# A change to a kernel

A Trainium2 kernel in raw Bass. Each change is traced through the code before it is run; then its result is given, and at the end why.

## The inputs

From the reference program:

~~~python
kernel_name = 'mk_gnn_preln_d1_gnn_r8_89997f'
_drawn_inputs = setup_inputs
def setup_inputs(seed: int=0):
    np.random.seed(seed)
    _w = jnp.asarray
    def _rec_inputs():
        import jax
        import jax.numpy as jnp
        _gk = jax.random.key(seed)
        x = -0.0009044 + 1 * jax.random.normal(jax.random.fold_in(_gk, 1), (12500, 32), jnp.float32)
        _s = jax.random.randint(jax.random.fold_in(_gk, 2), (200000,), 0, 12500, jnp.int32)
        _d = jax.random.randint(jax.random.fold_in(_gk, 3), (200000,), 0, 12500, jnp.int32)
        _loop = jnp.arange(12500, dtype=jnp.int32)
        src = jnp.concatenate([_s, _d, _loop])
        dst = jnp.concatenate([_d, _s, _loop])
        _o = jnp.argsort(dst, stable=True)
        src = src[_o]
        dst = dst[_o]
        edge_attr_32 = 0.000196303 + 1.00016 * jax.random.normal(jax.random.fold_in(_gk, 11), (412500, 32), jnp.float32)
        return (x, src, dst, edge_attr_32)
    x, src, dst, edge_attr_32 = _rec_inputs()
    def _L0_gnn_setup():
        import jax, jax.numpy as jnp
        import numpy as np
        N_NODES = 6250
        N_EDGES = 100000
        X_DIM = 32
        E_DIM = 32
        HID = 64
        OUT = 32
        key = jax.random.key(seed)
        ks = jax.random.split(key, 6)
        x = jax.random.normal(ks[0], (N_NODES, X_DIM), dtype=jnp.float32)
        edge_index = jax.random.randint(ks[1], (2, N_EDGES), 0, N_NODES, dtype=jnp.int64)
        edge_attr = jax.random.normal(ks[2], (N_EDGES, E_DIM), dtype=jnp.float32)
        in_dim = 2 * X_DIM + E_DIM
        W1 = jax.random.normal(ks[3], (in_dim, HID), dtype=jnp.float32) * (1.0 / np.sqrt(in_dim))
        b1 = jnp.zeros((HID,), dtype=jnp.float32)
        W2 = jax.random.normal(ks[4], (HID, OUT), dtype=jnp.float32) * (1.0 / np.sqrt(HID))
        b2 = jnp.zeros((OUT,), dtype=jnp.float32)
        return {'x': x, 'edge_index': edge_index, 'edge_attr': edge_attr, 'W1': W1, 'b1': b1, 'W2': W2, 'b2': b2}
    _L0_gnn_all = _L0_gnn_setup()
    _L0_gnn_in = {k: v for k, v in _L0_gnn_all.items() if k in ('W1', 'b1', 'W2', 'b2')}
    del _L0_gnn_all
    return {'x': x, 'src': src, 'dst': dst, 'edge_attr_32': edge_attr_32, 'L0_gnn_W1': _L0_gnn_in['W1'], 'L0_gnn_b1': _L0_gnn_in['b1'], 'L0_gnn_W2': _L0_gnn_in['W2'], 'L0_gnn_b2': _L0_gnn_in['b2']}
def setup_inputs(seed=0):
    import zlib
    import numpy as np
    out = dict(_drawn_inputs(seed))
    spreads = {'L0_gnn_b1': (0.0, 0.1), 'L0_gnn_b2': (0.0, 0.1)}
    factors = {}
    for name, (base, spread) in spreads.items():
        noise = np.random.default_rng([zlib.crc32(name.encode()), seed]).standard_normal(out[name].shape)
        drawn = base * np.exp(spread * noise) if base else spread * noise
        out[name] = jnp.asarray(drawn.astype(out[name].dtype))
    for name, factor in factors.items():
        out[name] = (out[name] * factor).astype(out[name].dtype)
    return out
~~~

## The kernel

This version passes the check below. Parts that the changes do not touch are left out, as marked.

~~~python
from contextlib import ExitStack
# ... lines 2 to 7 stand in the diff
ALU = mybir.AluOpType
ACT = mybir.ActivationFunctionType
AX = mybir.AxisListType
P = 128
Q = 4
COLS = 8
CE = P * COLS
RING = 8
# ... lines 16 to 21 stand in the diff
EPS = 1e-5
def gnn_layer(nc, x, src, dst, edge_attr, W1, b1, W2, b2, out):
    N, D = x.shape
    E = src.shape[0]
    HID = W1.shape[1]
    C = -(-E // CE)
    LAST = E - CE
    T = -(-N // P)
    TAIL = N - (T - 1) * P
# ... lines 31 to 36 stand in the diff
    assert FULLP < P
    h_dram = nc.dram_tensor("h_rows", (N, D), F32, kind="Internal").ap()
    term_dram = nc.dram_tensor("term_rows", (NP_ROWS, HID), F32, kind="Internal").ap()
# ... lines 40 to 45 stand in the diff
    with ctx:
        def sb(name, shape, dt=F32):
            return ctx.enter_context(nc.sbuf_tensor(name, shape, dt))
        def pb(name, shape=(P, 4 * P)):
            return ctx.enter_context(nc.psum_tensor(name, list(shape), F32))
        def sem(name):
# ... lines 52 to 59 stand in the diff
        idx_ring = sb("idx_ring", [P, RING, COLS], I32)
        loc_ring = sb("loc_ring", [P, RING, ANY], BF16)
        keep_ring = sb("keep_ring", [P, RING, 2 * P], BF16)
        end_ring = sb("end_ring", [P, RING, COLS], BF16)
        term_ring = sb("term_ring", [P, RING, P])
        edge_hot = sb("edge_hot", [P, 2, 2, 2 * P])
        end_hot = sb("end_hot", [P, 2, COLS, WIN])
        feat_t = sb("feat_t", [P, 2, 4 * P])
# ... lines 68 to 81 stand in the diff
        b1_col = sb("b1_col", [P, 1])
        b2_col = sb("b2_col", [P, 1])
        wrong = sb("wrong", [P, NB + 2])
        places = sb("places", [P, 2, NB])
        worst = sb("worst", [P, 1])
        flag_f = sb("flag_f", [1, 1])
        flag = sb("flag", [1, 1], I32)
        any_idx = sb("any_idx", [P, 2, Q], I32)
        mean = sb("mean", [P, T])
        var = sb("var", [P, T])
# ... lines 92 to 97 stand in the diff
        term_stage = best[:, 0:T * HID].rearrange("p (t k) -> p t k", k=HID)
# ... lines 99 to 105 stand in the diff
        ps_val = pb("ps_val")
        ps_biased = pb("ps_biased")
# ... lines 108 to 110 left out
        ps_spare = pb("ps_spare")
        val_sums = ps_val[:, 0:2 * P]
        biased = ps_biased[:, 0:2 * P]
# ... lines 114 to 119 stand in the diff
        PIECES = [(0, FULLP // 16 * 16), (FULLP // 16 * 16, FULLP)]
        s_names = """const_ready root_ready blocks_ready attr_set w_in row_pad pads dst_in firsts_in x_win_in
# ... lines 122 to 127 stand in the diff
            any_in any_gather_begun any_turned any_t_ready any_hid_sum any_hid_ready
            any_val_sum any_val_ready any_begun any_zero any_done any_all_done"""
        S = {n: sem(n) for n in s_names.split()}
        s_gather = [sem(f"gathered{r}") for r in range(RING)]
# ... lines 132 to 137 stand in the diff
        s_staged_out = [sem(f"stage_out{n}") for n in range(2)]
        s_ht_turned, s_ht_out, s_term_made, s_term_out = (
            [sem(f"{n}{par}") for par in range(2)]
# ... lines 141 to 143 left out
        part = Q * -(-TG // 4)
        h_parts = [(a, min(a + part, T)) for a in range(0, T, part)]
        out_parts = [(a, min(a + OUT_PART, T)) for a in range(0, T, OUT_PART)]
# ... lines 147 to 153 stand in the diff
        def later(i, n):
            return not known(i) or n > 0
        def steps(eng, step, after={}):
            for v in range(PRE):
                step(0, v)
                if v in after:
                    after[v]()
# ... lines 161 to 166 stand in the diff
            any_step(E // ANY, E - ANY)
        def even_dmas(dma, dram, tile, to_dram, t0, t1, done):
# ... lines 169 to 178 left out
        def win_dmas(dma, dram, tile, to_dram, t0, t1, done):
            full = min(t1, T - 1)
            d = dram[t0 * P:full * P, :].rearrange("(t p) d -> p t d", p=P)
            s_ = tile[:, t0:full, :]
            (dma(d, s_) if to_dram else dma(s_, d)).then_inc(done, 16)
            if t1 == T:
                d = dram[(T - 1) * P:N, :]
                s_ = tile[0:TAIL, T - 1, :]
                (dma(d, s_) if to_dram else dma(s_, d)).then_inc(done, 16)
# ... lines 188 to 205 left out
        def _(sp):
            for n, (a, z) in enumerate(halves):
                even_dmas(sp.dma_start, x, x_even, False, a, z, s_x[n])
            sp.dma_start(x_even[FULLP:FULLP + 1, REST:T, :],
                         x[0:T - REST, :].rearrange("(p t) d -> p t d", p=1)).then_inc(s_x[1], 16)
            def load_idx(at, slot):
                sp.dma_start(idx_ring[:, slot, :].rearrange("p (b q) -> p b q", b=2),
# ... lines 213 to 218 stand in the diff
                             loc_dram[bass.ds(s, 1), :].rearrange("a (r e) -> (a r) e", r=2).unsqueeze(1)
                             .broadcast_to([2, WIN, ANY])).then_inc(s_aux[slot], 16)
                for b in range(2):
                    sp.dma_start(term_ring[HID * b:HID * b + HID, slot, HID * b:HID * b + HID],
                                 term_dram[bass.ds(first, WIN), :]).then_inc(s_aux[slot], 16)
                sp.dma_start(keep_ring[:, slot, :],
                             keep_dram[bass.ds(s, 1), :].rearrange("a (q c) -> (a q) c", q=Q).unsqueeze(1)
                             .broadcast_to([Q, D, 2 * P])).then_inc(s_aux[slot], 16)
                sp.dma_start(end_ring[:, slot, :], end_dram[bass.ds(s, 1), :].rearrange("a (p k) -> (a p) k", p=P)
# ... lines 228 to 242 stand in the diff
            sp.dma_start(firsts[:, C - 1:C],
                         dst[LAST:LAST + 1].rearrange("(a c) -> a c", a=1)).then_inc(S["firsts_in"], 16)
            for n, (a, z) in enumerate(halves):
# ... lines 246 to 252 stand in the diff
                r = rows_of(b)
                sp.wait_ge(S["keep_staged"], b + 1)
                sp.dma_start(keep_dram[b * P:b * P + r, :],
                             keep_stage[0:r, b % 2, :, :].rearrange("p q c -> p (q c)")).then_inc(s_staged_out[b % 2], 16)
                sp.wait_ge(S["end_staged"], b + 1)
# ... lines 258 to 264 stand in the diff
                sp.wait_ge(s_term_out[0], (groups + 1) // 2)
# ... lines 266 to 273 stand in the diff
                sp.wait_ge(s_staged_out[n], 48 * ((NB + 1 - n) // 2))
            sp.wait_ge(S["term_stored"], 16 * (1 + len(h_parts)))
            for s in range(RING - LAG):
                load_aux(s, s)
            def step(s, slot, at):
                sp.wait_ge(S["feat_turned"], s - (RING - 1))
                load_idx(at, slot)
# ... lines 281 to 298 stand in the diff
                def any_step(c, at):
                    sp.wait_ge(S["any_done"], c + 1)
                    sp.dma_start(feat[:, 0, 0:Q, D:2 * D],
# ... lines 302 to 314 left out
        def _(pool):
            nc.gpsimd.memset(ident[:], 0.0).then_inc(S["const_ready"], 1)
            pool.wait_ge(S["const_ready"], 1)
            nc.gpsimd.affine_select(out=ident[:], in_=ident[:], compare_op=ALU.not_equal, fill=1.0, base=0,
# ... lines 319 to 324 stand in the diff
                    k = HID * a + D * z
                    pool.dma_start(w1_blk[k:k + D, HID * a:HID * a + HID], W1[row:row + D, :]).then_inc(S["w_in"], 16)
                pool.dma_start(w2_blk[HID * a:HID * a + HID, D * a:D * a + D], W2).then_inc(S["w_in"], 16)
# ... lines 328 to 333 stand in the diff
            def step(i, v):
                slot = v % RING
# ... lines 336 to 345 stand in the diff
                def any_step(c, at):
# ... lines 347 to 356 left out
        def _(pe):
            pe.wait_ge(S["const_ready"], 2)
            pe.wait_ge(S["w_in"], 16 * NBD)
            def turn_h(g):
                for n, (a, z) in enumerate(h_parts):
                    if a == Q * g:
                        pe.wait_ge(s_hwin[n], 32 if z == T else 16)
# ... lines 364 to 369 left out
            for g in range(TG):
# ... lines 371 to 373 left out
                pe.matmul(ps_made[g % 2][:, 2 * P:4 * P], turned_h[g % 2][:, g // 2 % 2, :],
                          w1_dst[:].rearrange("p t k -> p (t k)"), start=True, stop=True
                          ).then_inc(s_term_made[g % 2], 1)
                if g + 2 < TG:
# ... lines 378 to 384 stand in the diff
                for c in range(4):
                    to = 2 * P * (c % 2) + P * (c // 2)
                    mm = pe.transpose(ps_feat[:, to:to + P],
                                      feat[:, slot, 2 * c:2 * c + 2, :].rearrange("p a k -> p (a k)"), ident[:])
                mm.then_inc(S["feat_turned"], 1)
            def first_layer(i, v):
                slot, two = v % RING, v % 2
                pe.wait_ge(S["feat_t_ready"], i * RING + v + 1)
# ... lines 393 to 398 stand in the diff
                          start=False, stop=True, skip_group_check=True).then_inc(S["hid_sum"], 1)
            def second_layer(i, v):
# ... lines 401 to 404 left out
                for r in range(2):
                    mm = pe.matmul(val_sums[HID * r:HID * r + HID, :], w2_blk[:],
                                   hidden[:, two, r, :, :].rearrange("p b n -> p (b n)"), start=True, stop=True,
                                   skip_group_check=True)
                mm.then_inc(S["val_sum"], 1)
            def turn_ends(i, v):
# ... lines 411 to 414 left out
                for b in range(2):
                    mm = pe.transpose(ps_ends[:, P * b:P * b + P], running[:, two, b, :], ident[:])
                mm.then_inc(S["ends_turned"], 1)
            def pick_ends(i, v):
# ... lines 419 to 423 left out
                for b in range(2):
                    mm = pe.matmul(ps_pick, ends[:, two, b, :],
# ... lines 426 to 447 stand in the diff
            pick_ends(0, C - 2)
            turn_ends(0, C - 1)
            pick_ends(0, C - 1)
            pe.wait_ge(S["flag_ready"], 1)
            with pe.If(pe.value_load(flag[0:1, 0:1], min_val=0, max_val=1)):
                def any_step(c, at):
# ... lines 454 to 458 left out
                    pe.transpose(ps_ends[:, 0:P], ends[:, 0, 0, :], ident[:]).then_inc(S["any_turned"], 1)
                    pe.wait_ge(S["any_t_ready"], c * 2 + 2)
                    for k in range(2):
                        pe.matmul(ps_hid[:, P * k:P * k + P], w1_blk[:], feat_t[:, 0, P * k:P * k + P],
                                  start=True, stop=False, skip_group_check=True)
                        mm = pe.matmul(ps_hid[:, P * k:P * k + P],
# ... lines 465 to 468 left out
                    for k in range(2):
                        mm = pe.matmul(val_sums[HID * k:HID * k + HID, 0:P], w2_blk[:],
# ... lines 471 to 475 left out
            for g in range(TG):
# ... lines 477 to 479 left out
                for t in range(Q * g, min(Q * g + Q, T)):
                    mm = pe.transpose(bank[:, P * (t % Q):P * (t % Q) + P], best[:, P * t:P * t + P], ident[:])
                mm.then_inc(S["fin_turned"], 1)
        @block.scalar
        def _(act):
# ... lines 485 to 503 left out
            for b in range(NB):
# ... lines 505 to 507 left out
                for half in range(2):
                    mm = nc.scalar.activation(
                        loc_stage[0:r, b % 2, :].rearrange("r (a c b p) -> r b p c a", a=2, b=2, c=2)[:, half, :, :, :],
                        dst_rows[0:r, b, ANY * half:ANY * half + ANY].rearrange("r (p c a) -> r p c a", c=2, a=2),
# ... lines 512 to 517 stand in the diff
                load_attr((v + AHEAD) * CE, v % AHEAD)
            def rectify(i, v):
# ... lines 520 to 526 left out
            def take_features(i, v, at):
                act.wait_ge(S["feat_turned"], i * RING + v + 1)
                nc.scalar.copy(feat_t[:, v % 2, :], ps_feat[:]).then_inc(S["feat_t_ready"], 1)
# ... lines 530 to 539 left out
            def step(i, v, at):
# ... lines 541 to 552 left out
            turns = (C - lead) // RING - 2
# ... lines 554 to 566 left out
            with act.If(act.value_load(flag[0:1, 0:1], min_val=0, max_val=1)):
                def any_step(c, at):
                    act.wait_ge(S["any_turned"], c + 1)
                    nc.scalar.copy(feat_t[:, 0, 0:2 * P], ps_feat[:, 0:2 * P]).then_inc(S["any_t_ready"], 1)
                    nc.scalar.copy(running[:, 0, 0, :], ps_ends[:, 0:P]).then_inc(S["any_t_ready"], 1)
# ... lines 572 to 579 left out
        def _(dve):
            nc.vector.memset(root_first[:], 1.0).then_inc(S["root_ready"], 1)
            nc.vector.memset(w1_blk[:], 0.0).then_inc(S["blocks_ready"], 1)
# ... lines 583 to 591 stand in the diff
            n = 0
            for i, (a, z) in enumerate(halves):
                dve.wait_ge(s_x[i], PER_HALF[i] + 16 * i)
                nc.vector.reduce_sum(mean[0:NPART, a:z], x_even[0:NPART, a:z, :], AX.X).then_inc(S["norm_step"], 1)
                dve.wait_ge(S["norm_step"], n + 1)
                nc.vector.tensor_scalar(mean[0:NPART, a:z], mean[0:NPART, a:z], 1.0 / D, None,
                                        ALU.mult).then_inc(S["norm_step"], 1)
                dve.wait_ge(S["norm_step"], n + 2)
                nc.vector.tensor_tensor(cent[0:NPART, a:z, :], x_even[0:NPART, a:z, :],
                                        mean[0:NPART, a:z].unsqueeze(2).broadcast_to([NPART, z - a, D]),
                                        ALU.subtract).then_inc(S["cent_done"], 1)
# ... lines 603 to 608 left out
            nc.vector.tensor_scalar(var[0:NPART, :], var[0:NPART, :], 1.0 / D, EPS, ALU.mult,
                                    ALU.add).then_inc(S["var_ready"], 1)
# ... lines 611 to 613 left out
            for a, z in halves:
                nc.vector.scalar_tensor_tensor(out=h_even[0:NPART, a:z, :], in0=cent[0:NPART, a:z, :],
# ... lines 616 to 621 stand in the diff
            nc.vector.tensor_scalar(base[:, 1, :], base[:, 0, :], -1.0, None, ALU.mult).then_inc(S["base_step"], 1)
            nc.vector.tensor_scalar(base[:, 2, :], base[:, 0, :], 1.0, None, ALU.subtract).then_inc(S["base_step"], 1)
            for n in range(2):
                nc.vector.memset(is_end[n][:, CE - Q:CE], 1.0).then_inc(S["stage_pad"], 1)
            dve.wait_ge(S["base_step"], 3)
            dve.wait_ge(S["stage_pad"], 2)
            for b in range(NB):
# ... lines 629 to 645 left out
                for half in range(2):
                    lo = ANY * half
                    mm = nc.vector.scalar_tensor_tensor(
# ... lines 649 to 652 left out
                mm.then_inc(S["end_staged"], 1)
            nc.vector.tensor_reduce(places[:, 0, :], dst_rows[:, :, 0:Q], AX.X, ALU.min).then_inc(S["check_step"], 1)
# ... lines 655 to 657 left out
            nc.vector.tensor_tensor(places[:, 0, :], base[:, 0, :], places[:, 0, :],
                                    ALU.subtract).then_inc(S["check_step"], 1)
            nc.vector.tensor_tensor(places[:, 1, :], places[:, 1, :], base[:, 0, :],
                                    ALU.subtract).then_inc(S["check_step"], 1)
            dve.wait_ge(S["check_step"], 4)
            nc.vector.tensor_scalar(places[:, 1, :], places[:, 1, :], WIN - 1.0, None,
                                    ALU.subtract).then_inc(S["check_step"], 1)
            dve.wait_ge(S["check_step"], 5)
# ... lines 666 to 678 stand in the diff
                                             keep_ring[:, v % RING, :], biased, 0.0, ALU.mult,
                                             ALU.max).then_inc(S["run_ready"], 1)
            def place_edges(i, v):
# ... lines 682 to 684 left out
                nc.vector.tensor_scalar(edge_hot[:, v % 2, :, :].rearrange("p b c -> p (b c)"),
                                        loc_ring[:, v % RING, :], place[:, 0:1], None,
                                        ALU.is_equal).then_inc(S["edge_hot_ready"], 1)
            def place_ends(i, v):
                if later(i, v - 1):
                    dve.wait_ge(S["pick_ready"], i * RING + v - 1)
                nc.vector.tensor_tensor(end_hot[:, v % 2, :, :], iota_view,
                                        end_ring[:, v % RING, :].unsqueeze(2).broadcast_to([P, COLS, WIN]),
                                        ALU.is_equal).then_inc(S["end_hot_ready"], 1)
            def keep_best(i, v):
                at = dve.value_load(firsts[0:1, bass.ds(i * RING + v, 1)], min_val=0, max_val=N - 1)
# ... lines 696 to 699 left out
                    dve.wait_ge(S["best_zero"], 1)
                for q in range(Q):
# ... lines 702 to 715 stand in the diff
            def check():
                dve.wait_ge(S["flag_turned"], 1)
# ... lines 718 to 724 stand in the diff
            place_ends(0, C - 1)
            keep_best(0, C - 2)
            scan(0, C - 1)
            keep_best(0, C - 1)
            dve.wait_ge(S["best_done"], C)
            dve.wait_ge(S["flag_ready"], 1)
            with dve.If(dve.value_load(flag[0:1, 0:1], min_val=0, max_val=1)):
                nc.vector.memset(best[:], 0.0).then_inc(S["any_zero"], 1)
                dve.wait_ge(S["any_zero"], 1)
                dve.sem_inc(S["any_done"], 1)
                def any_step(c, at_):
# ... lines 736 to 738 left out
                    with dve.Fori(0, P) as p:
                        for q in range(Q):
                            at = dve.value_load(any_dst[0:1, bass.ds(p * Q + q, 1)], min_val=0, max_val=N - 1)
# ... lines 742 to 747 left out
            dve.wait_ge(S["x_win_in"], 32)
            n = 0
            for i, (a, z) in enumerate(out_parts):
# ... lines 751 to 758 left out
                nc.vector.tensor_tensor(result[:, a:z, :], result[:, a:z, :], h_win[:, a:z, :],
                                        ALU.max).then_inc(S["fin_step"], 1)
# ... lines 761 to 769 stand in the diff
    import numpy as np
# ... lines 771 to 784 left out
~~~

## The check

Each version is built for the chip and then run in the instruction-level simulator with its race detector on. The run must end, and the outputs must be finite and agree with the reference within bounds. A version can fail by a data race, a semaphore race, a deadlock, NaN or inf, wrong values, a read of memory that it has not written, or a refusal by the build. The simulator fills memory that was never written with NaN and refuses most reads of bytes that still belong to an earlier tile. The race detector takes semaphore waits and drains, with what follows from them, as order. Queue order serves between TensorE's matmuls and transposes, except in the row-tile case below; on another engine it does not order a compute instruction's write after an earlier compute instruction's read, whatever the distance. It also counts as data races, when nothing orders them, two engines on one PSUM bank and 32-partition quadrant, reads included; two matmuls from different row tiles of one tiling mode into one bank and quadrant; and two Pool instructions in which different Q7 cores both read or both write the same 16 partitions, the cores being counted from each operand's start partition. A wait on an engine's compute instruction covers its earlier compute instructions. Most reads of SBUF or PSUM bytes last written under another tensor's name are refused, padding included.

## Change 1, to the kernel above

~~~diff
--- before.py
+++ after.py
@@ -2,6 +2,8 @@
 import concourse.bass as bass
 from concourse import mybir
 F32 = mybir.dt.float32
+F32R = mybir.dt.float32r
+F16 = mybir.dt.float16
 BF16 = mybir.dt.bfloat16
 I32 = mybir.dt.int32
 U32 = mybir.dt.uint32
@@ -16,6 +18,9 @@
 PRE = 3
 LAG = 2
 AHEAD = 4
+MIX = P
+GROUP = 8
+KEYS = 4
 WIN = 64
 ANY = P * Q
 OUT_PART = 28
@@ -31,6 +36,10 @@
     TG = -(-T // Q)
     NB = -(-C // P)
     NP_ROWS = T * P + WIN
+    BATCHES = (C - PRE) // 2
+    CLASSES = -(-T // GROUP)
+    ONE_TILE = T - GROUP * (CLASSES - 1) <= Q
+    assert ONE_TILE
     assert D == 32 and HID == 64 and W2.shape[1] == D and (C - PRE) % RING == 0
     FULLP = N // T
     REST = N - FULLP * T
@@ -40,6 +49,7 @@
     loc_dram = nc.dram_tensor("loc_rows", (C, CE), BF16, kind="Internal").ap()
     keep_dram = nc.dram_tensor("keep_rows", (C, CE), BF16, kind="Internal").ap()
     end_dram = nc.dram_tensor("end_rows", (C, CE), BF16, kind="Internal").ap()
+    key_dram = nc.dram_tensor("key_rows", (PRE + 2 * BATCHES + 2, 2 * MIX), F16, kind="Internal").ap()
     def rows_of(b):
         return min(P, C - b * P)
     ctx = ExitStack()
@@ -52,8 +62,10 @@
             return ctx.enter_context(nc.semaphore(name))
         best = sb("best", [P, NP_ROWS])
         h_win = sb("h_win", [P, Q * TG, D])
-        x_even = sb("x_even", [P, T, D])
-        dst_rows = sb("dst_rows", [P, NB, CE], I32)
+        hot = sb("hot", [P, CLASSES, 2 * MIX], F32R)
+        table = [sb(f"table{n}", [P, Q * TG, D], F32R) for n in range(2)]
+        masked = sb("masked", [P, 2, 2 * MIX])
+        key_ring = sb("key_ring", [P, KEYS, 2, 2, MIX], F16)
         firsts = sb("firsts", [1, C], I32)
         feat = sb("feat", [P, RING, COLS, 2 * D])
         attr_ring = sb("attr_ring", [P, AHEAD, COLS * D])
@@ -68,14 +80,15 @@
         hidden = sb("hidden", [P, 2, 2, 2, P])
         running = sb("running", [P, 2, 2, P])
         ends = sb("ends", [P, 2, 2, P])
-        loc_stage = sb("loc_stage", [P, 2, CE], BF16)
-        keep_stage = sb("keep_stage", [P, 2, Q, 2 * P], BF16)
-        end_stage = sb("end_stage", [P, 2, CE], BF16)
         zeros = sb("zeros", [WIN, HID])
         ident = sb("ident", [P, P])
         iota_i = sb("iota_i", [P, WIN], I32)
         place_i = sb("place_i", [P, 1], I32)
         place = sb("place", [P, 1])
+        class_i = sb("class_i", [P, CLASSES], I32)
+        class_at = sb("class_at", [P, CLASSES])
+        group_at = sb("group_at", [P, 2])
+        w1_rep = sb("w1_rep", [P, HID])
         w1_blk = sb("w1_blk", [P, P])
         w1_dst = sb("w1_dst", [P, Q, HID])
         w2_blk = sb("w2_blk", [P, 2 * D])
@@ -92,6 +105,20 @@
         rstd = sb("rstd", [P, T])
         base = sb("base", [P, 3, NB])
         root_first = sb("root_first", [P, 1])
+        x_even = h_win[:, 0:T, :]
+        x_win = feat[:].rearrange("p r c k -> p (r c k)")[:, 0:T * D].rearrange("p (t d) -> p t d", d=D)
+        at = T * HID
+        dst_rows = best[:, at:at + NB * CE].bitcast(I32).rearrange("p (b e) -> p b e", b=NB)
+        at += NB * CE
+        src_half = best[:, at:at + NB * ANY].bitcast(I32).rearrange("p (b e) -> p b e", b=NB)
+        assert at + NB * ANY <= NP_ROWS
+        loc_stage, end_stage = (loc_ring[:].rearrange("p r e -> p (r e)")[:, n * 2 * CE:(n + 1) * 2 * CE].rearrange(
+            "p (a e) -> p a e", a=2) for n in range(2))
+        keep_stage = keep_ring[:].rearrange("p (a q) e -> p a q e", a=2)
+        key_part = [z.bitcast(I32).rearrange("p (b e) -> p b e", b=NB)
+                    for z in (ends[:].rearrange("p a b c -> p (a b c)"), masked[:].rearrange("p t e -> p (t e)"))]
+        key_stage = key_ring[:].rearrange("p k c a e -> p (k c a e)")[:, 0:NB * 2 * MIX].rearrange(
+            "p (b a e) -> p b a e", b=NB, a=2)
         cent = best[:, 0:T * D].rearrange("p (t d) -> p t d", d=D)
         sq = best[:, T * D:2 * T * D].rearrange("p (t d) -> p t d", d=D)
         h_even = sq
@@ -99,7 +126,7 @@
         turned_h = [running[:, par, :, :] for par in range(2)]
         falls = [end_hot[:].rearrange("p a k n -> p (a k n)"), edge_hot[:].rearrange("p a b c -> p (a b c)")]
         is_end = [feat_t[:].rearrange("p a c -> p (a c)"), hidden[:].rearrange("p a r c n -> p (a r c n)")]
-        result = feat[:].rearrange("p r c k -> p (r c k)")[:, 0:Q * TG * D].rearrange("p (t d) -> p t d", d=D)
+        result = best[:, 0:Q * TG * D].rearrange("p (t d) -> p t d", d=D)
         any_dst = loc_ring[0:1, 0:2, :].rearrange("p r e -> p (r e)").bitcast(I32)
         ps_feat = pb("ps_feat")
         ps_hid = pb("ps_hid")
@@ -114,6 +141,7 @@
         ps_ends = ps_turned[:, 0:2 * P]
         ps_pick = ps_picked[:, 0:Q * WIN]
         ps_flag = ps_spare[:, 0:P]
+        row_sums = [ps_spare[:, 2 * MIX * t:2 * MIX * t + 2 * MIX] for t in range(2)]
         ps_made = [ps_biased, ps_spare]
         iota_view = ps_iota[:].rearrange("p (k n) -> p k n", n=WIN)
         fin_bank = [ps_feat[:], ps_hid[:], ps_val[:], ps_spare[:]]
@@ -122,6 +150,7 @@
             cent_done sq_done var_ready std_ready norm_step h_even_done h_stored
             base_step fall_done keep_staged end_staged loc_staged stage_pad zeros_ready term_stored
             chunk_begun feat_turned feat_t_ready edge_hot_ready end_hot_ready hid_sum hid_ready val_sum val_ready
+            src_in key_step key_staged key_stored high_ready low_ready cols_cleared hot_ready hot_used mask_done
             run_ready ends_turned ends_ready pick_ready best_done best_zero
             check_step worst_ready flag_turned flag_ready
             fin_turned fin_max fin_step out_ready out_done
@@ -132,6 +161,7 @@
         s_attr = [sem(f"attr_in{r}") for r in range(AHEAD)]
         s_idx = [sem(f"idx_in{r}") for r in range(RING)]
         s_aux = [sem(f"aux_in{r}") for r in range(RING)]
+        s_key = [sem(f"key_in{r}") for r in range(KEYS)]
         s_x = [sem(f"x_in{n}") for n in range(2)]
         s_hwin = [sem(f"h_win_in{n}") for n in range(4)]
         s_any_gather = [sem(f"any_gathered{q}") for q in range(Q)]
@@ -147,7 +177,7 @@
         PER_HALF = [16 * (sum(z > a for a, z in PIECES) + (REST > t0)) for t0, _ in halves]
         EVEN = sum(PER_HALF)
         attr = edge_attr.rearrange("e f -> (e f)")
-        NBD = 4 + 2 + 2 + 2 * Q
+        NBD = 4 + 2 + 2 + 3 * Q
         AUX = 16 * 5
         def known(s):
             return isinstance(s, int)
@@ -161,6 +191,9 @@
             with eng.Fori(0, (C - PRE) // RING) as i:
                 for u in range(RING):
                     step(i, PRE + u)
+        def got(slot, turn):
+            per = 16 * (COLS - 1)
+            return 16 * COLS + turn * per if slot < PRE else turn * per + per
         def any_steps(eng, any_step):
             with eng.Fori(0, E // ANY) as c:
                 any_step(c, c * ANY)
@@ -213,6 +246,10 @@
                              src[at:at + CE].rearrange("(b p q) -> p b q", b=2, q=Q)
                              if known(at) else src[bass.ds(at, CE)].rearrange("(b p q) -> p b q", b=2, q=Q)
                              ).then_inc(s_idx[slot], 16)
+            def load_key(row, slot):
+                sp.dma_start(key_ring[:, slot, :, :, :].rearrange("p c a e -> p (c a e)"),
+                             key_dram[bass.ds(row, 2), :].rearrange("(o c) e -> o (c e)", o=1)
+                             .broadcast_to([P, 4 * MIX])).then_inc(s_key[slot], 16)
             def load_aux(s, slot):
                 first = sp.value_load(firsts[0:1, bass.ds(s, 1)], min_val=0, max_val=N - 1)
                 sp.dma_start(loc_ring[:, slot, :],
@@ -228,15 +265,20 @@
                              ).then_inc(s_aux[slot], 16)
             for s in range(RING):
                 load_idx(s * CE, s)
-            sp.wait_ge(S["row_pad"], 1)
+            sp.wait_ge(S["row_pad"], 2)
             for b in range(NB):
                 whole = min(P, C - 1 - b * P)
                 sp.dma_start(dst_rows[0:whole, b, :],
                              dst[b * P * CE:(b * P + whole) * CE].rearrange("(r e) -> r e", e=CE)
                              ).then_inc(S["dst_in"], 16)
+                sp.dma_start(src_half[0:whole, b, :],
+                             src[b * P * CE:(b * P + whole) * CE].rearrange("(r e) -> r e", e=CE)[:, 0:ANY]
+                             ).then_inc(S["src_in"], 16)
                 if b == NB - 1:
                     sp.dma_start(dst_rows[whole:whole + 1, b, :],
                                  dst[LAST:E].rearrange("(r e) -> r e", r=1)).then_inc(S["dst_in"], 16)
+                    sp.dma_start(src_half[whole:whole + 1, b, :],
+                                 src[LAST:LAST + ANY].rearrange("(r e) -> r e", r=1)).then_inc(S["src_in"], 16)
             sp.dma_start(firsts[:, 0:C - 1],
                          dst[0:(C - 1) * CE].rearrange("(a c e) -> a c e", a=1, e=CE)[:, :, 0],
                          allow_slow_non_contiguous=True).then_inc(S["firsts_in"], 16)
@@ -246,7 +288,7 @@
                 sp.wait_ge(S["h_even_done"], n + 1)
                 even_dmas(sp.dma_start, h_dram, h_even, True, a, z, S["h_stored"])
             sp.wait_ge(S["h_stored"], EVEN)
-            sp.wait_ge(S["pads"], 1)
+            sp.wait_ge(S["pads"], 2)
             for n, (a, z) in enumerate(h_parts):
                 win_dmas(sp.dma_start, h_dram, h_win, False, a, z, s_hwin[n])
             for b in range(NB):
@@ -258,7 +300,14 @@
                 sp.dma_start(end_dram[b * P:b * P + r, :], end_stage[0:r, b % 2, :]).then_inc(s_staged_out[b % 2], 16)
                 sp.wait_ge(S["loc_staged"], b + 1)
                 sp.dma_start(loc_dram[b * P:b * P + r, :], loc_stage[0:r, b % 2, :]).then_inc(s_staged_out[b % 2], 16)
+            sp.wait_ge(S["key_staged"], 1)
+            for b in range(NB):
+                r = rows_of(b)
+                sp.dma_start(key_dram[b * P:b * P + r, :], key_stage[0:r, b, :, :].rearrange("r a e -> r (a e)")
+                             ).then_inc(S["key_stored"], 16)
             sp.wait_ge(S["zeros_ready"], 1)
+            sp.dma_start(key_dram[C:C + 2, :].rearrange("c (p k) -> (c p) k", k=32), zeros[0:16, 0:16].bitcast(F16)
+                         ).then_inc(S["key_stored"], 16)
             sp.dma_start(term_dram[T * P:NP_ROWS, :], zeros[:]).then_inc(S["term_stored"], 16)
             for a, z in h_parts:
                 groups = -(-z // Q)
@@ -266,8 +315,9 @@
                 sp.wait_ge(s_term_out[1], groups // 2)
                 sp.dma_start(term_dram[a * P:z * P, :].rearrange("(t p) k -> p t k", p=P),
                              term_stage[:, a:z, :]).then_inc(S["term_stored"], 16)
-            sp.wait_ge(S["h_stored"], EVEN)
-            win_dmas(sp.dma_start, x, x_even, False, 0, T, S["x_win_in"])
+            sp.wait_ge(S["key_stored"], 16 * (NB + 1))
+            for m in range(KEYS):
+                load_key(PRE + 2 * m, m)
             sp.wait_ge(S["firsts_in"], 32)
             sp.wait_ge(S["blocks_ready"], 3)
             for n in range(2):
@@ -281,18 +331,29 @@
                 if not known(s) or s - LAG >= RING:
                     sp.wait_ge(S["pick_ready"], s - (LAG + RING - 1))
                 load_aux(s - LAG, (slot - LAG) % RING)
-            turns = (C - LAG - 1 - RING) // RING
-            for s in range(RING, RING + LAG):
+            def next_key(i, n):
+                sp.wait_ge(S["mask_done"], i * 8 + 2 * (n - KEYS + 1))
+                load_key(i * 8 + (PRE + 2 * n), n % KEYS)
+            ahead = RING + 4
+            turns = (C - 1 - ahead) // RING
+            for s in range(RING, ahead):
                 step(s, s % RING, s * CE)
             with sp.Fori(0, turns) as i:
                 for u in range(RING):
-                    v = RING + LAG + u
+                    v = ahead + u
                     step(i * RING + v, v % RING, i * (RING * CE) + v * CE)
-            for s in range(RING + LAG + RING * turns, C):
+                    if u % 2 == 0:
+                        next_key(i, KEYS + u // 2)
+            for s in range(ahead + RING * turns, C):
                 step(s, s % RING, s * CE if s < C - 1 else LAST)
+                if s % 2 == 0:
+                    next_key(0, (s - 4) // 2)
             for s in range(C - LAG, C):
                 sp.wait_ge(S["pick_ready"], s - (RING - 1))
                 load_aux(s, s % RING)
+            next_key(0, BATCHES)
+            sp.wait_ge(S["feat_turned"], C)
+            win_dmas(sp.dma_start, x, x_win, False, 0, T, S["x_win_in"])
             sp.wait_ge(S["best_done"], C)
             sp.wait_ge(S["flag_ready"], 1)
             with sp.If(sp.value_load(flag[0:1, 0:1], min_val=0, max_val=1)):
@@ -319,6 +380,7 @@
                                     pattern=[[-1, P]], channel_multiplier=1).then_inc(S["const_ready"], 1)
             nc.gpsimd.iota(iota_i[:], pattern=[[1, WIN]], base=1, channel_multiplier=0).then_inc(S["const_ready"], 1)
             nc.gpsimd.iota(place_i[:], pattern=[[0, 1]], base=0, channel_multiplier=1).then_inc(S["const_ready"], 1)
+            nc.gpsimd.iota(class_i[:], pattern=[[P, CLASSES]], base=0, channel_multiplier=1).then_inc(S["const_ready"], 1)
             pool.wait_ge(S["blocks_ready"], 3)
             for a in range(2):
                 for z, row in enumerate((0, 2 * D)):
@@ -328,6 +390,7 @@
                 pool.dma_start(b1_col[HID * a:HID * a + HID, :], b1.rearrange("(p a) -> p a", a=1)).then_inc(S["w_in"], 16)
             pool.wait_ge(S["pads"], 1)
             for t in range(Q):
+                pool.dma_start(w1_rep[D * t:D * t + D, :], W1[0:D, :]).then_inc(S["w_in"], 16)
                 pool.dma_start(w1_dst[D * t:D * t + D, t, :], W1[D:2 * D, :]).then_inc(S["w_in"], 16)
                 pool.dma_start(b2_col[D * t:D * t + D, :], b2.rearrange("(p a) -> p a", a=1)).then_inc(S["w_in"], 16)
             pool.wait_ge(S["h_stored"], EVEN)
@@ -336,10 +399,11 @@
                 pool.wait_ge(s_idx[slot], (i + v // RING) * 16 + 16)
                 pool.sem_inc(S["chunk_begun"], 1)
                 for k in range(COLS):
-                    nc.gpsimd.indirect_dma_start(
-                        feat[:, slot, k, 0:D], None, h_dram,
-                        bass.IndirectOffsetOnAxis(ap=idx_ring[:, slot, k:k + 1].bitcast(U32), axis=0),
-                    ).then_inc(s_gather[slot], 16)
+                    if k != Q - 1 or (known(i) and v < PRE):
+                        nc.gpsimd.indirect_dma_start(
+                            feat[:, slot, k, 0:D], None, h_dram,
+                            bass.IndirectOffsetOnAxis(ap=idx_ring[:, slot, k:k + 1].bitcast(U32), axis=0),
+                        ).then_inc(s_gather[slot], 16)
             steps(pool, step)
             pool.wait_ge(S["flag_ready"], 1)
             with pool.If(pool.value_load(flag[0:1, 0:1], min_val=0, max_val=1)):
@@ -378,7 +442,7 @@
                     turn_h(g + 2)
             def turn_features(i, v):
                 slot, turn = v % RING, i + v // RING
-                pe.wait_ge(s_gather[slot], turn * (16 * COLS) + 16 * COLS)
+                pe.wait_ge(s_gather[slot], got(slot, turn))
                 pe.wait_ge(S["attr_set"], i * RING + v + 1)
                 if later(i, v):
                     pe.wait_ge(S["feat_t_ready"], i * RING + v)
@@ -393,6 +457,12 @@
                 if later(i, v):
                     pe.wait_ge(S["hid_ready"], i * RING + v)
                 pe.matmul(ps_hid[:], w1_blk[:], feat_t[:, two, :], start=True, stop=False, skip_group_check=True)
+                if not known(i) or v >= PRE:
+                    m, part = i * 4 + (v - PRE) // 2, (v - PRE) % 2
+                    pe.wait_ge(S["mask_done"], m * 2 + 2)
+                    for t in range(2):
+                        pe.matmul(ps_hid[HID:P, 2 * P:3 * P], w1_rep[:], masked[:, t, MIX * part:MIX * part + MIX],
+                                  start=False, stop=False, skip_group_check=True)
                 pe.wait_ge(S["edge_hot_ready"], i * RING + v + 1)
                 pe.wait_ge(s_aux[slot], (i + v // RING) * AUX + AUX)
                 pe.matmul(ps_hid[:], term_ring[:, slot, :], edge_hot[:, two, :, :].rearrange("p b c -> p (b c)"),
@@ -426,22 +496,52 @@
                                    end_hot[:, two, Q * b:Q * b + Q, :].rearrange("p q n -> p (q n)"),
                                    start=(b == 0), stop=(b == 1))
                 mm.then_inc(S["pick_ready"], 1)
+            def select(m, classes):
+                for c in classes:
+                    if c == 0 and not (known(m) and m == 0):
+                        pe.wait_ge(S["mask_done"], m * 2)
+                    pe.wait_ge(S["hot_ready"], m * CLASSES + (c + 1))
+                    for t in range(1 if c == CLASSES - 1 else 2):
+                        last = CLASSES - 1 if t == 0 else CLASSES - 2
+                        for half in range(2):
+                            at = GROUP * c + Q * t
+                            mm = pe.matmul(row_sums[t], table[half][:, at:at + Q, :].rearrange("p t d -> p (t d)"),
+                                           hot[:, c, :], start=(c == 0 and half == 0),
+                                           stop=(c == last and half == 1), skip_group_check=True)
+                    mm.then_inc(S["hot_used"], 1)
+            GAPS = (((0, 1), (2,), (3, 4), (5,), (6,)), ((7, 8), (9, 10), (11, 12), (), ()))
             def step(i, v):
+                if not known(i) or v == PRE - 1:
+                    gaps = GAPS[(v - PRE + 1) % 2]
+                    m = i * 4 + (v - PRE + 1) // 2
+                else:
+                    gaps = ((),) * 5
+                    m = 0
                 if later(i, v):
                     first_layer(i, v - 1)
+                select(m, gaps[0])
                 if later(i, v - 1):
                     turn_ends(i, v - 2)
+                select(m, gaps[1])
                 turn_features(i, v)
+                select(m, gaps[2])
                 if later(i, v):
                     second_layer(i, v - 1)
+                select(m, gaps[3])
                 if later(i, v - 1):
                     pick_ends(i, v - 2)
+                select(m, gaps[4])
             def turn_worst():
                 pe.wait_ge(S["worst_ready"], 1)
                 pe.transpose(ps_flag[0:1, :], worst[:], ident[:]).then_inc(S["flag_turned"], 1)
             for par in range(2):
                 pe.wait_ge(s_term_out[par], (TG + 1 - par) // 2)
-            steps(pe, step, {1: turn_worst})
+            def begin_mixed():
+                turn_worst()
+                pe.wait_ge(S["low_ready"], 1)
+                pe.wait_ge(S["flag_ready"], 1)
+                pe.wait_ge(S["cols_cleared"], RING)
+            steps(pe, step, {1: begin_mixed})
             first_layer(0, C - 1)
             turn_ends(0, C - 2)
             second_layer(0, C - 1)
@@ -512,6 +612,8 @@
                         ACT.Identity, bias=base[0:r, 1, b:b + 1])
                 mm.then_inc(S["loc_staged"], 1)
             node_terms(act, nc.scalar.copy, 0)
+            act.wait_ge(S["pads"], 2)
+            nc.scalar.copy(table[0][:], h_win[:]).then_inc(S["high_ready"], 1)
             for v in range(RING):
                 set_attr(0, v)
                 act.wait_ge(S["attr_set"], v + 1)
@@ -583,9 +685,9 @@
             nc.vector.memset(w2_blk[:], 0.0).then_inc(S["blocks_ready"], 1)
             nc.vector.memset(term_ring[:], 0.0).then_inc(S["blocks_ready"], 1)
             nc.vector.memset(dst_rows[:, NB - 1, :], 0).then_inc(S["row_pad"], 1)
+            nc.vector.memset(src_half[:, NB - 1, :], 0).then_inc(S["row_pad"], 1)
             nc.vector.memset(wrong[:], 0.0)
-            nc.vector.memset(w1_dst[:], 0.0)
-            nc.vector.memset(h_win[:, T - 1:Q * TG, :], 0.0).then_inc(S["pads"], 1)
+            nc.vector.memset(w1_dst[:], 0.0).then_inc(S["pads"], 1)
             nc.vector.memset(zeros[:], 0.0).then_inc(S["zeros_ready"], 1)
             for n in range(2):
                 nc.vector.memset(keep_stage[:, n, :, 0:1], 0.0)
@@ -616,6 +718,9 @@
                                                scalar=0.0,
                                                in1=rstd[0:NPART, a:z].unsqueeze(2).broadcast_to([NPART, z - a, D]),
                                                op0=ALU.max, op1=ALU.mult).then_inc(S["h_even_done"], 1)
+            nc.vector.memset(h_win[:, T - 1:Q * TG, :], 0.0).then_inc(S["pads"], 1)
+            for slot in range(PRE, RING):
+                nc.vector.memset(feat[:, slot, Q - 1, 0:D], 0.0).then_inc(S["cols_cleared"], 1)
             dve.wait_ge(S["dst_in"], 16 * (NB + 1))
             nc.vector.tensor_copy(base[:, 0, :], dst_rows[:, :, 0]).then_inc(S["base_step"], 1)
             dve.wait_ge(S["base_step"], 1)
@@ -666,13 +771,47 @@
             nc.vector.tensor_reduce(wrong[:, NB:NB + 2], places[:], AX.X, ALU.max).then_inc(S["check_step"], 1)
             dve.wait_ge(S["check_step"], 6)
             nc.vector.tensor_reduce(worst[:], wrong[:], AX.X, ALU.max).then_inc(S["worst_ready"], 1)
-            dve.wait_ge(S["const_ready"], 4)
+            dve.wait_ge(S["src_in"], 16 * (NB + 1))
+            mixed_src = src_half[:].rearrange("p b (e q) -> p b e q", q=Q)[:, :, :, Q - 1]
+            high, low = key_part
+            nc.vector.tensor_scalar(high, mixed_src, 10, 7, ALU.logical_shift_right,
+                                    ALU.logical_shift_left).then_inc(S["key_step"], 1)
+            nc.vector.tensor_scalar(low, mixed_src, P - 1, None, ALU.bitwise_and).then_inc(S["key_step"], 1)
+            dve.wait_ge(S["key_step"], 2)
+            nc.vector.tensor_tensor(key_stage[:, :, 0, :], high, low, ALU.add).then_inc(S["key_step"], 1)
+            dve.wait_ge(S["key_step"], 3)
+            nc.vector.tensor_scalar(high, mixed_src, 7, GROUP - 1, ALU.logical_shift_right,
+                                    ALU.bitwise_and).then_inc(S["key_step"], 1)
+            dve.wait_ge(S["key_step"], 4)
+            nc.vector.tensor_copy(key_stage[:, :, 1, :], high).then_inc(S["key_staged"], 1)
+            dve.wait_ge(S["const_ready"], 5)
+            nc.vector.tensor_copy(class_at[:], class_i[:])
+            for k in range(Q):
+                for t in range(2):
+                    nc.vector.memset(group_at[D * k:D * k + D, t:t + 1], float(Q * t + k))
             nc.vector.tensor_copy(place[0:WIN, :], place_i[0:WIN, :])
             nc.vector.tensor_scalar(place[WIN:P, :], place_i[WIN:P, :], float(WIN), None, ALU.subtract)
             for k in range(COLS):
                 nc.vector.tensor_copy(iota_view[:, k, :], iota_i[:])
             nc.vector.engine_nop().then_inc(S["const_ready"], 1)
             node_terms(dve, nc.vector.tensor_copy, 1)
+            dve.wait_ge(S["high_ready"], 1)
+            nc.vector.tensor_tensor(table[1][:], h_win[:], table[0][:].bitcast(F32), ALU.subtract).then_inc(S["low_ready"], 1)
+            def build_hot(i, n, classes):
+                dve.wait_ge(s_key[n % KEYS], i * 16 + (n // KEYS * 16 + 16))
+                for c in classes:
+                    if later(i, n):
+                        dve.wait_ge(S["hot_used"], i * (4 * CLASSES) + ((n - 1) * CLASSES + c + 1))
+                    nc.vector.tensor_scalar(hot[:, c, :].rearrange("p (c e) -> p c e", c=2),
+                                            key_ring[:, n % KEYS, :, 0, :], class_at[:, c:c + 1], None,
+                                            ALU.is_equal).then_inc(S["hot_ready"], 1)
+            def mask_rows(i, n):
+                dve.wait_ge(S["hot_used"], i * (4 * CLASSES) + (n * CLASSES + CLASSES))
+                for t in range(2):
+                    nc.vector.scalar_tensor_tensor(
+                        out=masked[:, t, :].rearrange("p (c e) -> p c e", c=2), in0=key_ring[:, n % KEYS, :, 1, :],
+                        scalar=group_at[:, t:t + 1], in1=row_sums[t].rearrange("p (c e) -> p c e", c=2),
+                        op0=ALU.is_equal, op1=ALU.mult).then_inc(S["mask_done"], 1)
             def scan(i, v):
                 dve.wait_ge(S["val_ready"], i * RING + v + 1)
                 nc.vector.tensor_tensor_scan(running[:, v % 2, :, :].rearrange("p b c -> p (b c)"),
@@ -702,14 +841,26 @@
                     col = best[D * q:D * q + D, bass.ds(at, WIN)]
                     mm = nc.vector.tensor_tensor(col, ps_pick[D * q:D * q + D, WIN * q:WIN * q + WIN], col, ALU.max)
                 mm.then_inc(S["best_done"], 1)
+            EARLY, LATE = range(0, 7), range(7, CLASSES)
             def step(i, v):
                 if later(i, v - 1):
                     scan(i, v - 2)
                 place_edges(i, v)
+                if not known(i):
+                    if (v - PRE) % 2 == 0:
+                        build_hot(i, (v - PRE) // 2 + 1, EARLY)
+                        mask_rows(i, (v - PRE) // 2)
+                    else:
+                        build_hot(i, (v - PRE) // 2 + 1, LATE)
+                elif v:
+                    build_hot(i, 0, (EARLY, LATE)[v - 1])
                 if later(i, v):
                     place_ends(i, v - 1)
                 if later(i, v - 1):
                     keep_best(i, v - 2)
+                if known(i):
+                    dve.wait_ge(S["feat_turned"], v + 1)
+                    nc.vector.memset(feat[:, v, Q - 1, 0:D], 0.0).then_inc(S["cols_cleared"], 1)
                 if known(i) and v == 1:
                     dve.wait_ge(S["term_stored"], 16 * (1 + len(h_parts)))
                     nc.vector.memset(best[:], 0.0).then_inc(S["best_zero"], 1)
@@ -718,7 +869,7 @@
                 nc.vector.tensor_reduce(flag_f[:], ps_flag[0:1, :], AX.X, ALU.max).then_inc(S["check_step"], 1)
                 dve.wait_ge(S["check_step"], 7)
                 nc.vector.tensor_scalar(flag[:], flag_f[:], 0.0, None, ALU.is_gt).then_inc(S["flag_ready"], 1)
-            dve.wait_ge(S["const_ready"], 5)
+            dve.wait_ge(S["const_ready"], 6)
             dve.wait_ge(S["firsts_in"], 32)
             steps(dve, step, {1: check})
             scan(0, C - 2)
@@ -761,9 +912,9 @@
                 dve.wait_ge(S["fin_step"], i + 1)
                 if z == T:
                     nc.vector.tensor_tensor(result[0:TAIL, T - 1, :], result[0:TAIL, T - 1, :],
-                                            x_even[0:TAIL, T - 1, :], ALU.add)
+                                            x_win[0:TAIL, T - 1, :], ALU.add)
                     z = T - 1
-                nc.vector.tensor_tensor(result[:, a:z, :], result[:, a:z, :], x_even[:, a:z, :],
+                nc.vector.tensor_tensor(result[:, a:z, :], result[:, a:z, :], x_win[:, a:z, :],
                                         ALU.add).then_inc(S["out_ready"], 1)
 _OUT = "out_dram"
 def kernel(x, src, dst, edge_attr_32, L0_gnn_W1, L0_gnn_b1, L0_gnn_W2, L0_gnn_b2):
~~~

### Trace

1. The diff, in order.
- Constants: MIX=128, GROUP=8, KEYS=4, BATCHES, CLASSES; DRAM `key_dram`.
- SBUF: `hot`, two `table`, `masked`, `key_ring`, `class_i`, `class_at`, `group_at`, `w1_rep` added. `x_even`, `dst_rows` and the three stages become views of `h_win`, `best`, `loc_ring`, `keep_ring`. `x_win` goes on `feat`, `result` on `best`.
- PSUM: `row_sums` are two halves of `ps_spare`.
- Semaphores: src_in to mask_done, `s_key`; NBD rises by Q; `got` gives the new gather counts.
- SP: loads `src_half`, stores and loads keys, loads `x_win` late.
- Pool: a fifth iota, `w1_rep` loads, column 3 not gathered from v=3.
- PE: `select`, GAPS, extra matmuls in `first_layer`, `begin_mixed`.
- ACT: `table[0]`.
- DVE: key staging, `build_hot`, `mask_rows`, `cols_cleared` memsets.

2. Sizes. N=12500 and E=412500 give C=403, LAST=411476, T=98, TG=25, NB=4, NP_ROWS=12608, BATCHES=200, CLASSES=13. The last class holds two tiles, so `ONE_TILE` holds. Views on `best`: `dst_rows` 6272 to 10368, `src_half` 10368 to 12416, within 12608. Added SBUF per partition is about 13312 + 25600 + 2048 + 4096 bytes and small columns, against 41216 removed. Growth is near 4 KiB; the total is not formed here.

3. Do the views on `best` outlive their readers? DVE runs `nc.vector.memset(best[:], 0.0)` at v=1 after term_stored. SP issues those stores only after loc_staged, end_staged and key_staged, so ACT's and DVE's reads of `dst_rows` and `src_half` are finished. This closes.

4. Key layout. `high` is (src>>10)<<7 plus src&127, at most 1663, exact in F16. `class_at[p,c]` is p+128c. The second key is (src>>7)&7, compared with `group_at` = 4t+k. `key_stage` fills slots 0 and 1 of `key_ring`; SP waits key_stored >= 80, and four stores and the zero rows make 5 x 16 = 80. Rows 403 and 404 serve batch 200. Column 3 of `feat` lands at partitions 64 to 127, columns 2P to 3P, which is where `first_layer` adds `w1_rep`. These agree.

5. Key ring trips. SP loads n=4 at s=12 after mask_done >= 2, batch 0 masked. `turns` = (403-1-12)//8 = 48; the loop reaches n=195, and s=396, 398, 400, 402 load 196 to 199, then 200. DVE waits for slot n%4 at n//4*16+16. The counts match.

6. Gather counts. `got` gives 128 for slots 0 to 2 on turn 0 and 112 more per turn; slots 3 to 7 give 112 per turn. Pool issues eight gathers only for v<3. This closes.

7. Who writes column 3 of `feat` before PE transposes it at v>=3? DVE does. Slots 3 to 7 are cleared by `for slot in range(PRE, RING):`, five increments of cols_cleared. Slots 0 to 2 are cleared at the end of DVE's `step` for v = 0, 1, 2:
`dve.wait_ge(S["feat_turned"], v + 1)`
`nc.vector.memset(feat[:, v, Q - 1, 0:D], 0.0).then_inc(S["cols_cleared"], 1)`.
So cols_cleared is 6 after v=0, 7 after v=1, 8 after v=2, and the eighth needs feat_turned >= 3.

8. Where does PE wait on that count? `steps(pe, step, {1: begin_mixed})`, and `begin_mixed` holds `pe.wait_ge(S["cols_cleared"], RING)`, that is >= 8. `steps` runs `step(0, v)` and then `after[v]()`, so `begin_mixed` comes after PE's step(0,1) and before step(0,2). Each PE step raises feat_turned once, by `mm.then_inc(S["feat_turned"], 1)` after the last transpose in `turn_features`. At `begin_mixed` two steps have run, so feat_turned is 2.

9. Can the eighth increment come by another path? The memset of slot 2 is under `if known(i):` with v=2, and its wait asks for feat_turned >= 3. The third increment belongs to PE's `turn_features(0, 2)`, queued behind the wait for 8. No other printed line raises either semaphore during the prefix. PE waits on DVE, DVE waits on PE: a cycle.

10. Is the cycle reached? Before it PE waits for worst_ready, low_ready and flag_ready. flag_ready comes from DVE's `check`, run after DVE's step(0,1), whose memset needs feat_turned >= 2; that is met. low_ready needs high_ready from ACT and h_win from the loads; ACT raises it after `node_terms`. DVE at v=2 first runs scan(0,0), which depends on PE's step 1, then `build_hot(0,0,LATE)`, whose key wait is 16 and whose hot_used wait is skipped since `later(0,0)` is false. DVE therefore arrives at the wait for 3 and stops.

11. `row_sums`, in case PE went on. Both halves share one 2 KiB bank. `start=(c == 0 and half == 0)` is set for t=0 and again for t=1. The Trainium skill, on the PSUM page, says that a first_mm matmul clears the written bits of the whole bank on the quadrants it writes. The start for t=1 would thus clear t=0's bits, and class 1's first matmul for t=0 would overwrite class 0's sum. Sources 0 to 511 in mixed columns would lose their term. PE never reaches this: its first `select` is in step(0,2).

12. Other orders. `masked` is rewritten for batch n after hot_used n*13+13; PE's class 12 of batch n follows `first_layer` of the last chunk of batch n-1, so the reads are complete. `result` on `best`: group g writes tile g, read by transpose group g//4 <= g, already turned. `x_win` is loaded after feat_turned >= 403, but the fallback under the flag would overwrite `feat`; with about 33 edges per node a chunk spans about 31 nodes against WIN=64, so the flag is expected to stay 0.

13. Weighing. The cycle between `begin_mixed` and the third clearing memset holds on every schedule and comes before any mixed sum. The bank clear would give wrong values but lies behind it. The forecast is a hang early in the chunk prefix.

Verdict before the run: it deadlocks (chance of passing: 2 in 100).

### Result

The version deadlocked.

~~~text
DeadlockException: Deadlock detected!
simulate(): machine quiescent with 9 timeline(s) still parked — deadlock:
  Core 0: PE waits for DVE, DVE waits for PE.
  The program has branches, so an instruction said to be still to come may never run.
  Core 0: PE is stuck at I-1466 (EventSemaphore, just before kernel.py:459): cols_cleared (Sem140) is 7 and must be >= 8. DVE I-3268 (Memset, kernel.py:863) would add 1, but comes 9 instructions after I-3240, where DVE is stuck.
  Core 0: DVE is stuck at I-3240 (EventSemaphore, just before kernel.py:842): pick_ready (Sem147) is 0 and must be >= 1. PE I-1518 (Matmult, kernel.py:495) would add 1, but comes 40 instructions after I-1466, where PE is stuck; 10 more instructions would add to it.
  Core 0: PL is stuck at I-1208 (EventSemaphore, just before kernel.py:403): idx_in2 (Sem185) is 16 and must be >= 32. SP I-298 (DMACopy, kernel.py:245) would add 16, but SP is stuck at it; 2 more instructions would add to it.
  Core 0: SP is stuck at I-298 (DMACopy, kernel.py:245): feat_turned (Sem126) is 2 and must be >= 3. PE I-1495 (Matmult, kernel.py:451) would add 1, but comes 22 instructions after I-1466, where PE is stuck; 8 more instructions would add to it.
  Core 0: ACT is stuck at I-2562 (Activation, kernel.py:623): hid_sum (Sem130) is 1 and must be >= 2. PE I-1470
~~~

## Trying a fix

Steps 8 and 9: PE holds `cols_cleared` at 7 of 8. DVE halts at `pick_ready` 0 of 1, before step 9's memset wait; both increments follow in PE's `step(0, 2)`. The wait belongs after that step, before v=3. Step 11's `start` needs mending too.

~~~diff
--- before.py
+++ after.py
@@ -507,5 +507,5 @@
                             at = GROUP * c + Q * t
                             mm = pe.matmul(row_sums[t], table[half][:, at:at + Q, :].rearrange("p t d -> p (t d)"),
-                                           hot[:, c, :], start=(c == 0 and half == 0),
+                                           hot[:, c, :], start=(c == 0 and half == 0 and t == 0),
                                            stop=(c == last and half == 1), skip_group_check=True)
                     mm.then_inc(S["hot_used"], 1)
@@ -541,6 +541,7 @@
                 pe.wait_ge(S["low_ready"], 1)
                 pe.wait_ge(S["flag_ready"], 1)
+            def cols_ready():
                 pe.wait_ge(S["cols_cleared"], RING)
-            steps(pe, step, {1: begin_mixed})
+            steps(pe, step, {1: begin_mixed, 2: cols_ready})
             first_layer(0, C - 1)
             turn_ends(0, C - 2)
~~~

PE's `step(0, 2)` now supplies `pick_ready` 1 and `feat_turned` 3 before the wait for 8, and column 3 is first read ungathered at v=3. One bank clear per batch lets t=1 overwrite on clear bits and t=0 keep its sum. The main risk is a race or wrong value in the mixed loop, none of which has run yet. At i=0, `first_layer(i, 2)` multiplies `masked` still holding key integers, tiny as floats. A pass is likelier than not. Chance of passing: 72 in 100.

The patched version passed the check.

The run confirms the moved wait: the deadlock is gone and the mixed loop passes; the patched version was not run on a chip. The `start` hunk was tested only together with it, so it is not proven. Nothing of the change is given up. Holding v=3 for all eight clears is still stricter than its reads need: slot 0 is next read at v=8. Split counts in `turn_features` would serve too. The patch leaves the fallback hazard of step 12: with the flag set, SP's load into `feat[:, 0, 0:Q, D:2 * D]` goes over `x_win`, which the last adds read, and the pass is not shown to have taken that path.

## Why change 1 failed

The rule comes from the code: a queue must not wait for an increment that depends on its own later instructions. Before the change, PE's hook after v=1 was `turn_worst` alone, whose count DVE raises ahead of its chunk steps, and all eight columns of `feat` were gathered. A chip would hang too (not run); the Trainium skill's hang page lists unsatisfiable semaphore waits as a cause.

The trace in hindsight. Steps 7 to 9 decided it. Step 10 is false in "DVE therefore arrives at the wait for 3 and stops": DVE stopped earlier, on pick_ready. The cycle in step 9 is real, but DVE was parked at a wait for another increment of PE's `step(0, 2)`. Step 1 is false in "a fifth iota": `class_i` is Pool's third iota and the fifth increment of `const_ready`. Step 4 gives `high` the value of the whole first key, which is `high` plus `low`; `high` holds only the shifted part. Step 10 also rested on left-out `keep_best` lines, and step 12's order for `result` on left-out output lines.

Step 11's bank clear follows from what the Trainium skill's PSUM page says, but no run shows it: the failing version stopped before any mixed sum, and the patched version mends it along with the wait. The fit in SBUF, open in step 2, is settled: the build gave a program.

To carry over. When a wait is placed in an engine's queue, follow each increment that it needs back through the waits ahead of that increment on the engine that makes it, and check that none needs an instruction queued behind the new wait.
